# A change to a kernel

A Trainium2 kernel in raw Bass. Each change is traced through the code before it is run; then its result is given, and at the end why.

## The inputs

The reference program's inputs, by name, type and shape:

~~~text
x: float32 [16, 256, 256]
ctx_1024: float32 [16, 77, 256]
L0_attn_w_qkv: float32 [768, 256]
L0_attn_w_out: float32 [256, 256]
L0_attn_b_out: float32 [256]
L0_xattn_Wq: float32 [256, 256]
L0_xattn_bq: float32 [256]
L0_xattn_Wk: float32 [256, 256]
L0_xattn_bk: float32 [256]
L0_xattn_Wv: float32 [256, 256]
L0_xattn_bv: float32 [256]
L0_ffn_ln1_weight: float32 [256]
L0_ffn_ln1_bias: float32 [256]
L0_ffn_ln2_weight: float32 [256]
L0_ffn_ln2_bias: float32 [256]
L0_ffn_qkv_weight: float32 [384, 256]
L0_ffn_proj_weight: float32 [256, 256]
L0_ffn_router_weight: float32 [8, 256]
L0_ffn_moe_w1: float32 [8, 256, 512]
L0_ffn_moe_w2: float32 [8, 512, 256]
~~~

## The kernel

This version passes the check below. Parts that the changes do not touch are left out, as marked.

~~~python
from contextlib import ExitStack
import numpy as np
import concourse.bass as bass
from concourse import mybir
F32 = mybir.dt.float32
F32R = mybir.dt.float32r
BF16 = mybir.dt.bfloat16
I32 = mybir.dt.int32
U32 = mybir.dt.uint32
ALU = mybir.AluOpType
ACT = mybir.ActivationFunctionType
AX = mybir.AxisListType.X
P = 128
B, N, D = 16, 256, 256
TOKENS = B * N
C = D // P
T = N // P
HD = 16
CTX = 77
H, KV = 16, 4
REP = H // KV
NI = 4
SENDS = 3
GROUPS = TOKENS // P // NI
# ... lines 25 to 30 stand in the diff
REGION_START, REGION_KB = 143328, 84
EPS = 1e-5
LOW = -1e38
BIG = 3.4028234663852886e38
class Steps:
    def __init__(self, eng, sem):
        self.eng, self.sem, self.base, self.n = eng, sem, 0, 0
    def mark(self, ins):
        ins.then_inc(self.sem, 1)
        self.n += 1
        return self.base + self.n
    def need(self, value):
        self.eng.wait_ge(self.sem, value)
    def need_apart(self, value):
        wait_apart(self.eng, self.sem, value)
# ... lines 46 to 54 left out
def wait(eng, sem, value):
    if not isinstance(value, int) or value > 0:
        eng.wait_ge(sem, value)
def wait_apart(eng, sem, value):
    eng.wait_ge(sem, value)
# ... lines 60 to 68 left out
    def there(self):
        return not isinstance(self.n, int) or 0 <= self.n < B
def upto(n):
    return min(n, B) if isinstance(n, int) else n
class Memory:
    def __init__(self, nc, stack, prefix):
        self.nc, self.stack, self.prefix = nc, stack, prefix
    def sb(self, name, shape, dt=F32):
        return self.stack.enter_context(self.nc.sbuf_tensor(f"{self.prefix}_{name}", shape, dt))
    def ps(self, name, shape):
        return self.stack.enter_context(self.nc.psum_tensor(f"{self.prefix}_{name}", shape, F32))
    def sem(self, name):
        return self.stack.enter_context(self.nc.semaphore(f"{self.prefix}_{name}"))
# ... lines 82 to 85 left out
        ins = nc.tensor.matmul(out, a_lo, b_hi, start=False, stop=(stop and i == len(pairs) - 1))
    return ins
def layer_norm_stats(steps, nc, rows, stats, mv, to_pool):
    k = rows.shape[1]
    for t in range(k):
        last = steps.mark(nc.vector.bn_stats(stats[:, t, :], rows[:, t, :]))
    steps.need_apart(last)
    for t in range(k):
        ins = nc.vector.bn_aggr(mv[:, t, :], stats[:, t, :])
# ... lines 95 to 97 left out
def context_keys(nc, mem_all, dram, const, kept):
# ... lines 99 to 103 left out
    with ExitStack() as stack:
# ... lines 105 to 112 left out
        wk_in, wq_in, biases_in = m.sem("wk_in"), m.sem("wq_in"), m.sem("biases_in")
        ctx_in = [m.sem(f"ctx_in{i}") for i in range(PIECES)]
        bq_cols, piece_mm = m.sem("bq_cols"), m.sem("piece_mm")
        weights_high, weights_split = m.sem("weights_high"), m.sem("weights_split")
        act_read, dve_read = m.sem("act_read"), m.sem("dve_read")
        w_parts = {SPLIT_AFTER + 2 * c: ("w_qkv", slice(c, c + 1)) for c in range(C)} | {SPLIT_AFTER + 2 * C: ("w_out", slice(0, C))}
        part_in = [m.sem(f"part_in{i}") for i in range(C + 1)]
# ... lines 120 to 124 left out
        with nc.Block() as block:
            @block.sync
            def _(sp):
# ... lines 128 to 137 left out
                sp.dma_start(kept["w_v"][:, :, :], dram["xw_v"]).then_inc(kept["weights_in"], 16)
            @block.scalar
            def _(act):
                act.dma_start(b_k[:, :], dram["xb_k"]).then_inc(biases_in, 16)
                act.dma_start(b_q[:, :], dram["xb_q"]).then_inc(biases_in, 16)
                act.dma_start(kept["b_out"][:, :], dram["b_out"].partition_broadcast(P)).then_inc(kept["weights_in"], 16)
                act.dma_start(kept["b_v"][:, :], dram["xb_v"].partition_broadcast(P)).then_inc(kept["weights_in"], 16)
                act.wait_ge(biases_in, 32)
                for n in range(0, len(pieces), 2):
# ... lines 147 to 152 left out
                    else:
                        ins = nc.scalar.activation(qk[:, o, cols] if kind == "qk" else k_bias[:, cols], src, ACT.Copy)
                    ins.then_inc(act_read, 1)
                    if n in w_parts:
                        name, cs = w_parts[n]
                        act.wait_ge(part_in[(n - SPLIT_AFTER) // 2], 16)
                        nc.scalar.activation(kept[name + "_hi"][:, cs, :], whole[name][:, cs, :], ACT.Copy)\
                            .then_inc(weights_high, 1)
            @block.vector
            def _(dve):
                dve.wait_ge(biases_in, 32)
                nc.vector.tensor_copy(b_q_cols[:, :, :], bcast(b_q[:, :].unsqueeze(2), [P, C, P])).then_inc(bq_cols, 1)
                for n in range(1, len(pieces), 2):
# ... lines 166 to 169 left out
                    if kind == "k":
                        ins = nc.vector.tensor_scalar(k_t[:, o, cols], src, b_k[:, o:o + 1], None, ALU.add)
# ... lines 172 to 203 left out
def two_attentions(nc, mem_all, dram, const, kept, keep):
    with ExitStack() as stack:
# ... lines 206 to 208 left out
        qk, k_bias, weights_in = kept["qk"], kept["k_bias"], kept["weights_in"]
        resid, x2_out = keep["resid"], keep["x2_out"]
# ... lines 211 to 251 left out
        x_tok_in, ctx_in = ([m.sem(f"{n}{i}") for i in range(2)] for n in ("x_tok_in", "ctx_in"))
        s_ready, var_ready, var_done, rstd_ready = (
            [m.sem(f"{n}{i}") for i in range(2)] for n in ("s_ready", "var_ready", "var_done", "rstd_ready"))
        (ones_set, q_mm, kv_mm, sum_mm, num_mm, out_mm, q_exp, kv_act, att_mm, q_ready, k_ready, diag_ready, att_ready, att_high, att_split, x_high,
         x_split,
         bias_added, x1_ready, x1_bv_ready, x1_t_mm, s_mm, p_t_mm, v_mm, o_mm, x1_t_ready, sc_ready, exp_done,
         prob_t_ready, xv_ready, x2_ready, mean_scaled, shift_ready, own_var_step, x2_scale_ready, dve_step) = (m.sem(n) for n in (
# ... lines 259 to 274 left out
        with nc.Block() as block:
            @block.sync
            def _(sp):
# ... lines 278 to 280 left out
                def load_later_weights():
                    for name in ("ln1_w", "ln1_b", "ln2_w", "ln2_b"):
                        sp.dma_start(keep[name][:, :], dram[name]).then_inc(keep["weights_in"], 16)
                    for name in ("w_qkv2", "w_router"):
                        sp.dma_start(keep[name][:, :, :], dram[name]).then_inc(keep["weights_in"], 16)
                    for half in range(2):
                        sp.dma_start(keep["w_proj"][half * P // 2:(half + 1) * P // 2, :, :], dram["w_proj"])\
                          .then_inc(keep["weights_in"], 16)
# ... lines 289 to 304 left out
                def place_rows(k):
                    sp.wait_ge(x2_ready, k.n + 1)
                    sp.wait_ge(x2_scale_ready, k.n + 1)
                    for t in range(T):
                        eighths = slice(t * P // T + k.n, (t + 1) * P // T, B)
                        sp.dma_start(resid[eighths, :, :], x2[k.par][:, t, :]).then_inc(x2_out[k.par], 16)
# ... lines 311 to 322 left out
            def _(pool):
# ... lines 324 to 326 left out
                pool.wait_ge(weights_in, 48)
                def root(which, turns):
                    wait_apart(pool, var_ready[which], turns)
                    nc.gpsimd.tensor_scalar(var[which][:, :], mv[which][:, :, 1], EPS, None, ALU.add).then_inc(var_done[which], 1)
# ... lines 331 to 337 left out
                def step(k):
                    ahead, nxt, pre, old = k.off(2), k.off(1), k.off(-1), k.off(-2)
                    if pre.there:
# ... lines 341 to 343 left out
                        nc.gpsimd.tensor_tensor(x1_bv[pre.par][:, :, :], x1[pre.par][:, :, :],
                                                bcast(b_v[:, :].unsqueeze(1), [P, T, D]), ALU.add).then_inc(x1_bv_ready, 1)
                    if nxt.there:
                        pool.wait_ge(x_tok_in[nxt.par], nxt.turn * 16 + 16)
                        nc.gpsimd.tensor_tensor(x_tok[nxt.par][:, :, :], x_tok[nxt.par][:, :, :],
                                                bcast(b_out[:, :].unsqueeze(1), [P, T, D]), ALU.add).then_inc(bias_added, 1)
                    if ahead.there:
                        x_low(ahead)
                    if old.there:
# ... lines 353 to 362 left out
                        nc.gpsimd.tensor_scalar(own_var[:, :], own_var[:, :], EPS, None, ALU.add).then_inc(own_var_step, 1)
# ... lines 364 to 370 left out
            def _(act):
# ... lines 372 to 376 left out
                def kv_features(k, t):
# ... lines 378 to 383 left out
                    nc.scalar.activation(v[k.par][:, t, :, 0:P], p_kv[t][:, D:2 * D].rearrange("p (c e) -> p c e", c=C),
                                         ACT.Copy).then_inc(kv_act, 1)
                def high_x(k):
                    act.wait_ge(x_t_in[k.par], k.turn * 16 + 16)
                    wait(act, kv_mm, (k.n - 1) * T)
                    nc.scalar.activation(x_hi[k.par][:, :, :], x_t[k.par][:, :, :], ACT.Copy).then_inc(x_high, 1)
                def high_att(k):
                    act.wait_ge(att_mm, k.n + 1)
                    wait(act, out_mm, k.n)
                    nc.scalar.activation(att_hi[:, :, :], p_att[:, :, :], ACT.Copy).then_inc(att_high, 1)
                def x1_t_copy(k):
                    act.wait_ge(x1_t_mm, k.n + 1)
                    wait(act, s_mm, k.n)
                    nc.scalar.activation(x1_t[:, :, :], p_x1[:, :, :], ACT.Copy).then_inc(x1_t_ready, 1)
# ... lines 398 to 403 left out
                def prob_t_copy(k):
                    act.wait_ge(p_t_mm, k.n + 1)
                    wait(act, o_mm, k.n)
                    nc.scalar.activation(prob_t[:, :, :], p_p[0:CTX, 0:T * P].rearrange("p (t n) -> p t n", t=T),
                                         ACT.Copy).then_inc(prob_t_ready, 1)
                def xv_copy(k):
                    act.wait_ge(v_mm, k.n + 1)
                    nc.scalar.activation(xv[:, :], p_v[0:CTX, 0:D], ACT.Copy).then_inc(xv_ready, 1)
# ... lines 412 to 442 left out
            def _(dve):
                steps = Steps(dve, dve_step)
                def q_combine(k):
                    dve.wait_ge(q_exp, k.n + 1)
                    wait(dve, num_mm, k.n - 1)
                    nc.vector.scalar_tensor_tensor(q[k.par][:, :, :].rearrange("p c n -> p (c n)"), e_q[:, :], 1.0, r_q[:, :],
                                                   ALU.min, ALU.add).then_inc(q_ready, 1)
                def k_combine(n):
                    dve.wait_ge(kv_act, n.n * T + T)
                    wait(dve, sum_mm, n.n - 1)
                    nc.vector.scalar_tensor_tensor(k[n.par][:, :, :], e_k[:, :, :], 1.0, r_k[:, :, :],
                                                   ALU.min, ALU.add).then_inc(k_ready, 1)
# ... lines 455 to 466 left out
                def divide(n):
                    dve.wait_ge(num_mm, n.n + 1)
                    products = [p_num[t][:, 0:C * (P + P // HD)].rearrange("p (c e) -> p c e", c=C) for t in range(T)]
                    for t in range(T):
                        last = steps.mark(nc.vector.tensor_scalar(den[:, t, :].rearrange("p (c h) -> p c h", c=C),
                                                                  products[t][:, :, P:], 1e-6, None, ALU.add))
# ... lines 473 to 488 left out
                def sum_1(n):
                    dve.wait_ge(out_mm, n.n + 1)
                    dve.wait_ge(bias_added, n.n + 1)
                    nc.vector.tensor_tensor(s[0][:, :, :], p_out[:, :, :], x_tok[n.par][:, :, :], ALU.add)\
# ... lines 493 to 495 left out
                def sum_2(n):
# ... lines 497 to 501 left out
                    for t in range(T):
                        ins = nc.vector.scalar_tensor_tensor(s[1][:, t, :], p_o[:, t, :], total_rec[:, t:t + 1],
                                                             x1_bv[n.par][:, t, :], ALU.mult, ALU.add)
# ... lines 505 to 520 left out
                def scores(n):
                    dve.wait_ge(s_mm, n.n + 1)
                    wait(dve, exp_done, n.n * T)
                    steps.chain(nc.vector.tensor_tensor(
                        sc[:, :, :], p_s[:, :, 0:CTX],
                        bcast(k_bias[:, bass.ds(n.n * CTX, CTX)].unsqueeze(1), [P, T, CTX]), ALU.add))
# ... lines 527 to 552 left out
            def _(pe):
# ... lines 554 to 563 left out
                def project_kv(n, t):
                    wait(pe, kv_act, (n.n - 1) * T + t + 1)
                    rows = slice(t * P, (t + 1) * P)
                    split_products(nc, p_kv[t][:, :], [
                        ((x_hi[n.par][:, c, rows], x_lo[n.par][:, c, rows]), (w_qkv_hi[:, c, D:], w_qkv_lo[:, c, D:]))
# ... lines 569 to 598 left out
                def project_out(n):
                    pe.wait_ge(att_split, n.n + 1)
                    for t in range(T):
                        rows = slice(t * P, (t + 1) * P)
                        ins = split_products(nc, p_out[:, t, :], [
                            ((att_hi[:, c, rows], att_lo[:, c, rows]), (w_out_hi[:, c, :], w_out_lo[:, c, :]))
# ... lines 605 to 671 left out
                pe.wait_ge(weights_in, 48)
                pe.wait_ge(ones_set, 1)
                pipeline(step, plain_repeat(pe))
class Banks:
    def __init__(self, m, name, banks, order):
        self.banks = banks
        self.full = [m.sem(f"{name}_full{i}") for i in range(len(banks))]
        self.free = [m.sem(f"{name}_free{i}") for i in range(len(banks))]
# ... lines 680 to 685 left out
        bank, turn = self.turn(*what)
# ... lines 687 to 689 left out
        bank, turn = self.turn(*what)
# ... lines 691 to 693 left out
        bank, _ = self.turn(*what)
        return self.banks[bank], self.free[bank]
    def wait_read(self, eng, *what):
        bank, turn = self.turn(*what)
        eng.wait_ge(self.free[bank], turn + 1)
class Region:
    def __init__(self, nc, start, kbytes):
        self.nc, self.start, self.end = nc, start, start + kbytes * 1024
    def place(self, name, kbyte, shape, dt=F32):
        offset = self.start + int(kbyte * 1024)
        assert offset + 4 * int(np.prod(shape[1:])) <= self.end
        return self.nc.alloc_sbuf_tensor_at(f"region_{name}", shape, dt, offset=offset)
def part(words, at, *dims):
    size = int(np.prod(dims))
    names = [f"d{i}" for i in range(len(dims))]
    return words[:, at:at + size].rearrange(f"p ({' '.join(names)}) -> p {' '.join(names)}", **dict(zip(names, dims)))
class ExpertWeights:
    def __init__(self, nc, m, keep, w1_hi, w2_hi):
# ... lines 712 to 715 left out
        self.high_made = {n: m.sem(f"{n}_high") for n in ("w1", "w2")}
        self.split = {n: m.sem(f"{n}_split") for n in ("w1", "w2")}
    def make_high(self, name, e):
        rows = slice(e * self.per[name], (e + 1) * self.per[name])
        self.nc.scalar.activation(self.high[name][:, rows, :], self.keep[name][:, rows, :], ACT.Copy).then_inc(self.high_made[name], 1)
    def make_low(self, dve, name, e):
        dve.wait_ge(self.high_made[name], e + 1)
        rows = slice(e * self.per[name], (e + 1) * self.per[name])
        self.nc.vector.tensor_tensor(self.low[name][:, rows, :], self.keep[name][:, rows, :],
                                     self.high[name][:, rows, :].bitcast(F32), ALU.subtract).then_inc(self.split[name], 1)
# ... lines 726 to 762 left out
def batch_axis_attention(nc, m, dram, const, keep, weights, early):
    BLK = P // B
    HALF = P // 2
    w_qkv, w_proj, w_router, ln1_w, ln1_b, ln2_w, ln2_b = (
        keep[n] for n in ("w_qkv2", "w_proj", "w_router", "ln1_w", "ln1_b", "ln2_w", "ln2_b"))
# ... lines 768 to 770 left out
    rstd_h, shift_h = m.sb("rstd_h", [P, NI]), m.sb("shift_h", [P, NI])
    place = keep["place"]
    xh1 = place("xh1", 28, [P, NI, D])
    xn_t = place("xn_t", 32, [P, C, NI * P])
    q_t = [place(f"q_t{i}", 36 + 4 * i, [P, 2, BLK, REP, B]) for i in range(2)]
    k_diag = [place(f"k_diag{i}", 44 + 4 * i, [P, 2, BLK, KV, B]) for i in range(2)]
    v_turned = place("v_turned", 52, [P, BLK, 2, KV, B])
    v_diag = [place(f"v_diag{i}", 56 + 4 * i, [P, BLK, P]) for i in range(2)]
    prob = [place(f"prob{i}", 64 + 2 * i, [P, 32, B]) for i in range(2)]
    top, total, rec = ([m.sb(f"{n}{i}", [P, 32]) for i in range(2)] for n in ("top", "total", "rec"))
    prob_t = place("prob_t", 68, [P, 2, 4, P])
    o_t = place("o_t", 72, [P, REP, 2, P])
# ... lines 783 to 788 stand in the diff
    shifted = m.sb("shifted", [P, NI, E + 2])
    gate_sum = m.sb("gate_sum", [P, NI])
    gate_rec = m.sb("gate_rec", [P, NI])
    picked = m.sb("picked", [P, NI + 1, E], BF16)
    place = m.sb("place", [P, NI, E])
    masked = m.sb("masked", [P, NI, 2, E])
    hot = m.sb("hot", [P, NI, 2, E])
    slot = m.sb("slot", [P, NI, 2])
    tokens = m.sb("tokens", [P, TILES])
    tail_no = m.sb("tail_no", [P, 1])
    xh2, slot_u, count, experts, segments, one_e, tile_no, tail = (
        keep[n] for n in ("xh2", "slot_u", "count", "experts", "segments", "one_e", "tile_no", "tail"))
    resid, x2_out = keep["resid"], keep["x2_out"]
    def there(g):
        return 0 <= g < GROUPS
    order = []
    for n in range(-2, GROUPS + 1):
        for what, g, parts in (("s", n, 2), ("kv", n + 1, 1), ("q", n + 1, 2), ("p", n, 2), ("x", n + 2, 2), ("o", n, 2),
                               ("v", n + 1, 2), ("a", n, 2), ("h", n - 1, 2)):
            order += [(what, g, i) for i in range(parts) if there(g)]
# ... lines 809 to 815 stand in the diff
    def gpsimd_program(pool):
        done = s["pool_const"]
        nc.gpsimd.iota(experts[:, :], [[1, E]], base=0, channel_multiplier=0,
                       allow_small_or_imprecise_dtypes=True).then_inc(done, 1)
        nc.gpsimd.iota(segments[:, :], [[SEGMENT, E]], base=0, channel_multiplier=0,
                       allow_small_or_imprecise_dtypes=True).then_inc(done, 1)
        nc.gpsimd.memset(picked[:, NI, :], 0.0).then_inc(done, 1)
        nc.gpsimd.memset(count[:, :], 0.0).then_inc(done, 1)
        nc.gpsimd.memset(one_e[:, :], 1.0).then_inc(done, 1)
        nc.gpsimd.memset(tail[:, :], 0.0).then_inc(done, 1)
        nc.gpsimd.iota(tail_no[:, :], [[0, 1]], base=2 * TOKENS, channel_multiplier=1,
                       allow_small_or_imprecise_dtypes=True).then_inc(done, 1)
# ... lines 828 to 830 left out
                       allow_small_or_imprecise_dtypes=True).then_inc(done, 1)
        pool.wait_ge(done, 9)
        nc.gpsimd.memset(tail[:, D + 1:D + 3], -1.0).then_inc(done, 1)
        nc.gpsimd.tensor_copy(tail[:, D:D + 1], tail_no[:, :]).then_inc(done, 1)
        steps = Steps(pool, s["pool_step"])
        def root(g):
            wait_apart(pool, s["h_var"], g + 1)
            steps.chain(nc.gpsimd.tensor_scalar(var[:, :], mv_h[:, :, 1], EPS, None, ALU.add))
            wait(pool, s["xh2_ready"], g)
            steps.chain(nc.gpsimd.tensor_tensor(rstd_h[:, :], var[:, :], const["minus_half"][:, :], ALU.pow))
            steps.chain(nc.gpsimd.tensor_tensor(mean[:, :], mv_h[:, :, 0], rstd_h[:, :], ALU.mult))
            nc.gpsimd.tensor_scalar(shift_h[:, :], mean[:, :], -1.0, None, ALU.mult).then_inc(s["h_rstd"], 1)
# ... lines 843 to 858 stand in the diff
        root(GROUPS - 1)
# ... lines 860 to 866 stand in the diff
        for e in early:
            weights.make_high("w1", e)
        for par in range(2):
            act.wait_ge(x2_out[par], B // 2 * T * 16)
        def first_rows(g):
            if g >= 1:
                for c in range(C):
                    bank_of.wait_full(act, "x", g - 1, c)
            for u in range(NI):
                rows = resid[:, g * NI + u, :]
                ins = nc.scalar.activation(xh1[:, u, :], rows[:, 0:D], ACT.Identity, scale=rows[:, D:D + 1])
            ins.then_inc(s["xh1_ready"], 1)
        def second_rows(g):
# ... lines 880 to 884 left out
            for u in range(NI):
                ins = nc.scalar.activation(xh2[g % SENDS][:, u, 0:D], h_rows[:, u, :], ACT.Identity,
                                           bias=shift_h[:, u:u + 1], scale=rstd_h[:, u:u + 1])
            ins.then_inc(s["xh2_ready"], 1)
        def turned(g, what, out, scale, bias, ready):
            for c in range(C):
                bank, free = bank_of.read(act, what, g, c)
                nc.scalar.activation(out[:, c], bank[:, :], ACT.Identity, bias=bias[:, c:c + 1], scale=scale[:, c:c + 1])\
                  .then_inc(free, 1)
        def x_turned(g):
            if g >= 1:
                for j in range(2):
# ... lines 897 to 903 stand in the diff
            if g >= 2:
                for i in range(2):
                    bank_of.wait_full(act, "s", g - 2, i)
            for r in range(2):
                ins = nc.scalar.activation(
                    q_t[g % 2][:, :, :, 2 * j + r, :],
                    bank[:, r * 256:(r + 1) * 256].rearrange("p (i b t) -> p i b t", i=2, b=BLK), ACT.Copy, scale=HD ** -0.5)
            ins.then_inc(free, 1)
        def exponential(g, i):
            act.wait_ge(s["shift_done"], 2 * g + i + 1)
            nc.scalar.activation(prob[i][:, :, :], prob[i][:, :, :], ACT.Exp).then_inc(s["exp_done"], 1)
        def prob_turned(g, i):
# ... lines 916 to 919 left out
            nc.scalar.activation(prob_t[:, i, :, :], bank[:, :].rearrange("p (b n) -> p b n", n=P), ACT.Copy)\
              .then_inc(free, 1)
        def values(g, j):
            bank, free = bank_of.read(act, "v", g, j)
            if g >= 2:
                for y in range(2):
                    bank_of.wait_full(act, "o", g - 2, y)
            nc.scalar.activation(v_diag[g % 2][:, 4 * j:4 * j + 4, :], bank[:, :].rearrange("p (b n) -> p b n", n=P),
                                 ACT.Copy).then_inc(free, 1)
        def outputs(g, y):
            bank, free = bank_of.read(act, "o", g, y)
            if g >= 1:
                for i in range(2):
# ... lines 933 to 938 stand in the diff
        for n in range(-2, GROUPS):
            if there(n - 2):
                h_turned(n - 2)
            if there(n):
                exponential(n, 0)
                exponential(n, 1)
            if there(n + 2):
                first_rows(n + 2)
# ... lines 947 to 952 stand in the diff
            if there(n + 2):
                x_turned(n + 2)
            if there(n):
                outputs(n, 0)
                outputs(n, 1)
            if there(n + 1):
                values(n + 1, 0)
                values(n + 1, 1)
            if there(n - 2):
                gates(n - 2)
# ... lines 963 to 973 stand in the diff
        nc.scalar.activation(gelu_sample[:, :], one_e[:, :], ACT.Gelu_apprx_tanh)
        for e in range(4, E):
            weights.make_high("w2", e)
    def vector_program(dve):
        steps = Steps(dve, s["dve_step"])
        def second_statistics(g):
            wait(dve, s["h_rstd"], g)
            steps.need(added[g])
            layer_norm_stats(steps, nc, h_rows, stats_h, mv_h, s["h_var"])
        def keys(g):
            bank_of.wait_full(dve, "kv", g, 0)
            bank = bank_of.banks[bank_of.turn("kv", g, 0)[0]]
# ... lines 986 to 1020 left out
        def normalise_prob(g, i):
            dve.wait_ge(s["exp_done"], 2 * g + i + 1)
            steps.chain(nc.vector.tensor_reduce(total[i][:, :], prob[i][:, :, :], AX, ALU.add))
            steps.chain(nc.vector.reciprocal(rec[i][:, :], total[i][:, :]))
            nc.vector.tensor_tensor(prob[i][:, :, :], prob[i][:, :, :],
                                    bcast(rec[i][:, :].unsqueeze(2), [P, 32, B]), ALU.mult).then_inc(s["prob_ready"], 1)
        added = {}
        def add(g, i):
            bank, free = bank_of.read(dve, "a", g, i)
            wait(dve, s["keep_done"], 2 * g)
            wait(dve, s["xh2_ready"], g)
            h = h_rows[:, :, :].rearrange("p (y i) d -> p y i d", i=2)[:, :, i, :]
            x = resid[:, g * NI:(g + 1) * NI, 0:D].rearrange("p (y i) d -> p y i d", i=2)[:, :, i, :]
            added[g] = steps.mark(nc.vector.tensor_tensor(h, bank[:, :].rearrange("p (y d) -> p y d", y=2), x, ALU.add))
# ... lines 1035 to 1046 stand in the diff
            leader = best[:, :, 0:1]
            wait(dve, s["slots_ready"], g)
            steps.mark(nc.vector.tensor_tensor(shifted[:, :, 0:E], logits[:, :, :], bcast(leader, [P, NI, E]),
                                               ALU.subtract))
            steps.need(steps.mark(nc.vector.tensor_tensor(shifted[:, :, E:E + 2], best[:, :, 0:2],
                                                          bcast(leader, [P, NI, 2]), ALU.subtract)))
            dve.sem_inc(s["shifted_ready"], 1)
            for u in range(NI):
                last = steps.mark(nc.vector.max_index(best_at[:, u, :], best[:, u, :], logits[:, u, :]))
            steps.need(last)
            rows = xh2[g % SENDS]
            chosen = rows[:, :, D + 1:D + 3]
            steps.mark(nc.vector.tensor_copy(rows[:, :, D:D + 1], tokens[:, g * NI:(g + 1) * NI].unsqueeze(2)))
            steps.chain(nc.vector.tensor_copy(chosen, best_at[:, :, 0:2]))
            for k in range(2):
                last = steps.mark(nc.vector.tensor_tensor(hot[:, :, k, :], bcast(chosen[:, :, k:k + 1], [P, NI, E]),
                                                          bcast(experts[:, :].unsqueeze(1), [P, NI, E]), ALU.is_equal))
            steps.need(last)
            nc.vector.tensor_tensor(picked[:, 0:NI, :], hot[:, :, 0, :], hot[:, :, 1, :], ALU.add)\
                .then_inc(s["picked_ready"], 1)
        def route_slots(g):
            dve.wait_ge(s["gates_exp"], g + 1)
            steps.chain(nc.vector.tensor_reduce(gate_sum[:, :], shifted[:, :, 0:E], AX, ALU.add))
            steps.chain(nc.vector.reciprocal(gate_rec[:, :], gate_sum[:, :]))
# ... lines 1071 to 1077 stand in the diff
            steps.chain(nc.vector.tensor_tensor(place[:, :, :], place[:, :, :],
                                                bcast(segments[:, :].unsqueeze(1), [P, NI, E]), ALU.add))
            steps.chain(nc.vector.tensor_tensor(masked[:, :, :, :], bcast(place[:, :, :].unsqueeze(2), [P, NI, 2, E]),
                                                hot[:, :, :, :], ALU.mult))
            steps.chain(nc.vector.tensor_reduce(slot[:, :, :], masked[:, :, :, :], AX, ALU.add))
            nc.vector.tensor_copy(slot_u[g % SENDS][:, :, :], slot[:, :, :]).then_inc(s["slots_ready"], 1)
        for e in early:
            weights.make_low(dve, "w1", e)
        for par in range(2):
            dve.wait_ge(x2_out[par], B // 2 * T * 16)
        for n in range(-1, GROUPS):
            if there(n):
                score_top(n, 0)
                score_top(n, 1)
                normalise_prob(n, 0)
                normalise_prob(n, 1)
            if there(n + 1):
                keys(n + 1)
# ... lines 1096 to 1101 stand in the diff
                    route_slots(n - 2)
            if there(n):
                add(n, 0)
                add(n, 1)
            if there(n - 2) and n < GROUPS - 1:
                route_slots(n - 2)
# ... lines 1108 to 1113 stand in the diff
        route_slots(GROUPS - 1)
    def tensor_program(pe):
        ident = const["identity"]
        pe.wait_ge(keep["weights_in"], 128)
        def turn_rows(g, what, ready, rows):
            pe.wait_ge(ready, g + 1)
            for c in range(C):
                bank, full = bank_of.fill(pe, what, g, c)
                for u in range(NI):
                    ins = nc.tensor.transpose(bank[:, u * P:(u + 1) * P], rows[:, u, c * P:(c + 1) * P], ident[:, :])
                ins.then_inc(full, 1)
        def project(g):
# ... lines 1126 to 1135 left out
            features(bank[:, 0:256], REP)
            features(bank[:, 256:512], REP + 1).then_inc(full, 1)
# ... lines 1138 to 1161 left out
        def turn_prob(g, i):
            pe.wait_ge(s["prob_ready"], 2 * g + i + 1)
            bank, full = bank_of.fill(pe, "p", g, i)
            for b2 in range(4):
                ins = nc.tensor.transpose(bank[:, b2 * P:(b2 + 1) * P],
                                          prob[i][:, b2 * 8:(b2 + 1) * 8, :].rearrange("p n t -> p (n t)"), ident[:, :])
            ins.then_inc(full, 1)
        def turn_values(g):
            pe.wait_ge(s["v_turned"], g + 1)
            for j in range(2):
                bank, full = bank_of.fill(pe, "v", g, j)
                for b in range(4):
                    ins = nc.tensor.transpose(bank[:, b * P:(b + 1) * P],
                                              v_turned[:, 4 * j + b, :, :, :].rearrange("p i k t -> p (i k t)"), ident[:, :])
# ... lines 1176 to 1190 left out
        def attended(g):
            for y in range(2):
                bank_of.wait_read(pe, "o", g, y)
            fills = [bank_of.fill(pe, "a", g, i) for i in range(2)]
            for y in range(2):
                for r in range(REP):
                    for i, (bank, full) in enumerate(fills):
                        half = slice(HALF * i, HALF * (i + 1))
                        ins = nc.tensor.matmul(bank[:, y * D:(y + 1) * D], o_t[half, r, y, :], w_proj[half, r, :],
                                               start=(r == 0), stop=(r == REP - 1))
                        if (y, r) == (1, REP - 1):
                            ins.then_inc(full, 1)
# ... lines 1203 to 1217 stand in the diff
                                       bcast(picked[:, u:u + 1, :], [P, NI - u, E]), start=False, stop=(u == NI - 1))
            ins.then_inc(s["place_mm"], 1)
        for n in range(-2, GROUPS):
            last = n == GROUPS - 1
            if there(n):
                scores(n)
            if there(n + 1):
                project(n + 1)
            if there(n - 2):
                route(n - 2)
            if there(n):
                turn_prob(n, 0)
# ... lines 1230 to 1235 stand in the diff
                turn_values(n + 1)
            if last:
                count_places(n - 2)
            if there(n):
                attended(n)
            if there(n - 1):
                turn_rows(n - 1, "h", s["xh2_ready"], xh2[(n - 1) % SENDS])
# ... lines 1243 to 1251 stand in the diff
    count, experts, segments, one_e, tile_no = (keep[n] for n in ("count", "experts", "segments", "one_e", "tile_no"))
    n_tiles, up_to, before = m.sb("n_tiles", [P, E]), m.sb("up_to", [P, E]), m.sb("before", [P, E])
    tail_row, tail_i = m.sb("tail_row", [P, E]), m.sb("tail_i", [P, E], I32)
    count_i, tiles_i = m.sb("count_i", [P, E], I32), m.sb("tiles_i", [P, E], I32)
    place, xh2 = keep["place"], [rows[:, :, :].rearrange("p u d -> p (u d)") for rows in keep["xh2"]]
    wide, tables = place("wide", 68, [P, MOE_TILES, E]), place("tables", 70.25, [P, 6, MOE_TILES])
    hot_t, en_small = place("hot_t", 72, [P, MOE_TILES, E]), place("en_small", 74.25, [P, 22 * 4])
    skip_f, own_f, row_at, expert_f = (tables[:, i, :] for i in range(4))
    expert_i, first_i = (tables[:, i, :].bitcast(I32) for i in (4, 5))
    w1, w2 = keep["w1"], keep["w2"]
    w1_hi, w2_hi, w1_lo, w2_lo = weights.high["w1"], weights.high["w2"], weights.low["w1"], weights.low["w2"]
    xm = [part(xh2[0], i * ROW, ROW) for i in range(2)]
# ... lines 1264 to 1266 left out
    hid = [keep["w_proj"][:, 2 * i:2 * i + 2, :].rearrange("p r d -> p (r d)") for i in range(2)]
# ... lines 1268 to 1280 left out
    s = {n: m.sem(n) for n in names}
    xm_in = [m.sem(f"xm_in{i}") for i in range(2)]
    ym_out = [m.sem(f"ym_out{i}") for i in range(2)]
# ... lines 1284 to 1294 left out
    var_ready, var_done, rstd_ready, shift_ready, out_ready = (
        m.sem(n) for n in ("var_ready", "var_done", "rstd_ready", "shift_ready", "out_ready"))
    y_in = [m.sem(f"y_in{i}") for i in range(DEPTH)]
    out_stored = [m.sem(f"out_stored{i}") for i in range(2)]
# ... lines 1299 to 1307 left out
    def end_pool(pool):
        for j, (first, wide) in enumerate(TURNS):
# ... lines 1310 to 1312 left out
            nc.gpsimd.tensor_scalar(en_var[par][:, 0:wide], en_mv[par][:, 0:wide, 1], EPS, None, ALU.add)\
# ... lines 1314 to 1318 left out
    def end_vector(dve, steps):
# ... lines 1320 to 1326 left out
        dve.wait_ge(keep["keep_done"], GROUPS * 2)
        for j, (first, wide) in enumerate(TURNS):
            i, par = j % DEPTH, j % 2
            rows, more = y_rows[:, i, 0, 0:wide, :], y_rows[:, i, 1, 0:wide, :]
            dve.wait_ge(y_in[i], (j // DEPTH + 1) * 32)
            steps.chain(V.tensor_tensor(rows, rows, more, ALU.add))
            steps.chain(V.tensor_tensor(rows, rows, keep["resid"][:, first:first + wide, 0:D], ALU.add))
            wait(dve, shift_ready, j - 1)
            layer_norm_stats(steps, nc, rows, en_stats[par], en_mv[par], var_ready)
# ... lines 1336 to 1366 left out
    def sync_program(sp):
# ... lines 1368 to 1372 left out
        for i in range(SENDS):
            sp.wait_ge(keep["scattered"][i], (GROUPS + SENDS - 1 - i) // SENDS * NI * 2 * 16)
# ... lines 1375 to 1401 left out
    def scalar_program(act):
        act.wait_ge(keep["keep_done"], GROUPS * 2)
# ... lines 1404 to 1414 left out
        def hid_high(t, par):
            wait(act, s["y_mm"], t - 1)
            for half, cs in enumerate(HALVES):
                act.wait_ge(s["t_mm"], 2 * t + half + 1)
                nc.scalar.activation(hid_hi[par][:, cs, :], p_t[half], ACT.Copy).then_inc(s["hid_high"], 1)
# ... lines 1420 to 1433 left out
    def vector_program(dve):
        V = nc.vector
        steps = Steps(dve, s["dve_step"])
        def tile_table():
            steps.chain(V.tensor_scalar(count_i[:, :], count[:, :], float(P - 1), None, ALU.add))
            steps.chain(V.tensor_scalar(tiles_i[:, :], count_i[:, :], 7, None, ALU.logical_shift_right))
            steps.chain(V.tensor_copy(n_tiles[:, :], tiles_i[:, :]))
            steps.chain(V.tensor_tensor_scan(up_to[:, :], one_e[:, :], n_tiles[:, :], 0.0, ALU.mult, ALU.add))
            steps.chain(V.tensor_tensor(before[:, :], up_to[:, :], n_tiles[:, :], ALU.subtract))
            steps.chain(V.tensor_tensor(tail_row[:, :], count[:, :], segments[:, :], ALU.add))
# ... lines 1444 to 1447 left out
            steps.chain(V.tensor_reduce(expert_f[:, :], wide[:, :, :], AX, ALU.add))
# ... lines 1449 to 1451 left out
            for table, out in ((before, skip_f), (count, own_f)):
                steps.chain(V.tensor_tensor(wide[:, :, :], hot_t[:, :, :], bcast(table[:, :].unsqueeze(1), wide_shape), ALU.mult))
                steps.chain(V.tensor_reduce(out[:, :], wide[:, :, :], AX, ALU.add))
            steps.chain(V.tensor_tensor(skip_f[:, :], tile_no[:, :], skip_f[:, :], ALU.subtract))
            steps.chain(V.scalar_tensor_tensor(skip_f[:, :], skip_f[:, :], float(P), own_f[:, :], ALU.mult, ALU.min))
            steps.chain(V.scalar_tensor_tensor(row_at[:, :], expert_f[:, :], float(SEGMENT), skip_f[:, :],
                                               ALU.mult, ALU.add))
# ... lines 1459 to 1463 left out
        def gates_and_homes(t, par):
# ... lines 1465 to 1468 left out
            steps.chain(V.scalar_tensor_tensor(home_f[par][:, :], hit[:, 1:2], float(TOKENS), token[par][:, 0:1],
                                               ALU.mult, ALU.add))
            V.tensor_tensor(gate[par][:, :], hit_gate[:, 0:1], hit_gate[:, 1:2], ALU.add)\
# ... lines 1472 to 1581 left out
def constants(nc, m, dram):
# ... lines 1583 to 1594 left out
    step, dve_step = m.sem("const_step"), m.sem("const_dve_step")
    with nc.Block() as block:
# ... lines 1597 to 1618 left out
        def _(dve):
# ... lines 1620 to 1624 left out
            steps.chain(nc.vector.tensor_scalar(limit[:, :], limit[:, :], -1.0, -LOW, ALU.add, ALU.mult))
# ... lines 1626 to 1628 left out
            steps.chain(nc.vector.tensor_tensor(const["own_kv"][:, :], head_mask[:, 0:KV], head_mask[:, KV:2 * KV], ALU.add))
    return const
def decoder_kernel(nc, dram):
    with ExitStack() as stack:
        m = Memory(nc, stack, "all")
        def scratch(name, shape):
            return nc.dram_tensor(name, shape, F32, kind="Internal").ap()
        rows = "(t p) d -> p t d"
        dram = dict(dram)
        dram["x_rows"] = dram["x"].rearrange(rows, p=P)
        dram["moe_w1_rows"] = dram["moe_w1"].rearrange("p e c f -> p (e c) f")
        dram["moe_w2_rows"] = dram["moe_w2"].rearrange("p e k h -> p (e k) h")
        dram["dispatched"] = scratch("dispatched", [E * SEGMENT, ROW])
        dram["results"] = scratch("results", [2 * TOKENS + P, D])
        dram["results_of"] = [dram["results"][k * TOKENS:(k + 1) * TOKENS, :].rearrange("(p i) d -> p i d", p=P)
                              for k in range(2)]
        dram["out_group"] = dram["out"].rearrange("(t b i) d -> b t i d", t=B, b=P // B)
        const = constants(nc, m, dram)
# ... lines 1647 to 1653 stand in the diff
            kept = {"w_qkv_hi": n.sb("w_qkv_hi", [P, C, 3 * D], F32R), "w_qkv_lo": n.sb("w_qkv_lo", [P, C, 3 * D], F32R),
                    "w_out_hi": n.sb("w_out_hi", [P, C, D], F32R), "w_out_lo": n.sb("w_out_lo", [P, C, D], F32R),
                    "w_v": n.sb("w_v", [P, C, D]),
                    "x_t": [n.sb(f"x_t{i}", [P, C, N]) for i in range(2)], "x_t_in": [n.sem(f"x_t_in{i}") for i in range(2)],
                    "b_out": n.sb("b_out", [P, D]), "b_v": n.sb("b_v", [P, D]), "qk": n.sb("qk", [P, C, B * CTX]),
                    "k_bias": n.sb("k_bias", [P, B * CTX]), "weights_in": n.sem("weights_in")}
            context_keys(nc, m, dram, const, kept)
            two_attentions(nc, m, dram, const, kept, keep)
        keep |= {
            "xh2": [m.sb(f"xh2{i}", [P, NI, ROW]) for i in range(SENDS)],
            "slot_u": [m.sb(f"slot_u{i}", [P, NI, 2], U32) for i in range(SENDS)],
            "count": m.sb("count", [P, E]),
# ... lines 1666 to 1670 left out
            "scattered": [m.sem(f"scattered{i}") for i in range(SENDS)],
        }
        second_half(nc, dram, const, keep)
def kernel(x, ctx_1024, L0_attn_w_qkv, L0_attn_w_out, L0_attn_b_out, L0_xattn_Wq, L0_xattn_bq, L0_xattn_Wk, L0_xattn_bk,
           L0_xattn_Wv, L0_xattn_bv, L0_ffn_ln1_weight, L0_ffn_ln1_bias, L0_ffn_ln2_weight, L0_ffn_ln2_bias,
           L0_ffn_qkv_weight, L0_ffn_proj_weight, L0_ffn_router_weight, L0_ffn_moe_w1, L0_ffn_moe_w2):
    from concourse import bacc
    from concourse.bass_utils import run_bass_kernel_spmd
    def dense(a):
        return np.ascontiguousarray(a)
    def features_first(a):
        return dense(np.asarray(a).T.reshape(C, P, -1).transpose(1, 0, 2))
    def columns(a):
        return dense(np.asarray(a).reshape(C, P).T)
    def heads_by_turn(rows):
        return rows.reshape(KV, REP, HD, D).transpose(1, 0, 2, 3).reshape(H * HD, D)
    x_rows = np.asarray(x).reshape(TOKENS, D)
    arrays = {
        "x": dense(x_rows),
        "x_t": features_first(x_rows),
        "w_qkv": features_first(L0_attn_w_qkv),
        "w_out": features_first(L0_attn_w_out),
        "b_out": dense(L0_attn_b_out),
        "ctx_t": features_first(np.asarray(ctx_1024).reshape(-1, D)),
        "xw_q": dense(np.asarray(L0_xattn_Wq).reshape(C, P, D).transpose(1, 0, 2)),
        "xw_k": features_first(L0_xattn_Wk),
        "xw_v": features_first(L0_xattn_Wv),
        "xb_q": columns(L0_xattn_bq),
        "xb_k": columns(L0_xattn_bk),
        "xb_v": dense(L0_xattn_bv),
# ... lines 1701 to 1707 stand in the diff
        "ln1_b": columns(L0_ffn_ln1_bias),
        "ln2_w": columns(L0_ffn_ln2_weight),
        "ln2_b": columns(L0_ffn_ln2_bias),
    }
    nc = bacc.Bacc("TRN2", target_bir_lowering=False, num_devices=1)
    dram = {
        name: nc.dram_tensor(f"in_{name}_dram", a.shape, mybir.dt.from_np(a.dtype), kind="ExternalInput").ap()
        for name, a in arrays.items()
    }
    dram["out"] = nc.dram_tensor("out_0_dram", (TOKENS, D), F32, kind="ExternalOutput").ap()
    decoder_kernel(nc, dram)
    r = run_bass_kernel_spmd(nc, [{f"in_{name}_dram": a for name, a in arrays.items()}], core_ids=[0])
    return r.results[0]["out_0_dram"].reshape(B, N, D)
~~~

## The check

Each version is built for the chip and then run in the instruction-level simulator with its race detector on. The run must end, and the outputs must be finite and agree with the reference within bounds. A version can fail by a data race, a semaphore race, a deadlock, NaN or inf, wrong values, a read of memory that it has not written, or a refusal by the build. The simulator fills memory that was never written with NaN and refuses most reads of bytes that still belong to an earlier tile.

## Change 1, to the kernel above

~~~diff
--- before.py
+++ after.py
@@ -25,6 +25,7 @@
 TILES = TOKENS // P
 E, F = 8, 512
 K4 = F // P
+QUARTER = P // 4
 SEGMENT = TOKENS + P
 ROW = D + 5
 MOE_TILES = 2 * TOKENS // P + E - 1
@@ -783,6 +784,7 @@
     h_rows = place("h_rows", 76, [P, NI, D])
     xh2_t = place("xh2_t", 80, [P, C, NI, P])
     gelu_sample = m.sb("gelu_sample", [P, E])
+    logits_t = m.sb("logits_t", [P, P])
     logits = m.sb("logits", [P, NI, E])
     best = m.sb("best", [P, NI, 8])
     best_at = m.sb("best_at", [P, NI, 8], U32)
@@ -809,7 +811,7 @@
     bank_of = Banks(m, "bank", keep["banks"][:7], order)
     p_r = keep["banks"][7]
     names = ("pool_const h_var h_rstd xh1_ready k_ready v_turned shift_done exp_done prob_ready "
-             "h_ready keep_done xh2_ready logits_mm shifted_ready gates_exp picked_ready place_mm slots_ready "
+             "h_ready keep_done xh2_ready router_mm logits_t logits_mm shifted_ready gates_exp picked_ready place_mm slots_ready "
              "pool_step dve_step").split()
     s = {n: m.sem(n) for n in names}
     keep["keep_done"] = s["keep_done"]
@@ -843,16 +845,10 @@
         def scatter(g, tiles):
             wait_apart(pool, s["slots_ready"], g + 1)
             send_rows(nc, dram, keep, g, tiles)
-        def residual(g):
-            pool.wait_ge(s["h_ready"], 2 * g + 2)
-            for i in range(2):
-                rows = resid[:, g * NI + 2 * i:g * NI + 2 * i + 2, 0:D]
-                nc.gpsimd.tensor_tensor(rows, rows, h_rows[:, 2 * i:2 * i + 2, :], ALU.add).then_inc(s["keep_done"], 1)
         for n in range(1, GROUPS):
             if there(n - 3):
                 scatter(n - 3, range(0, 3))
             root(n - 1)
-            residual(n - 1)
             if there(n - 3):
                 scatter(n - 3, range(3, NI))
         scatter(GROUPS - 3, range(0, 3))
@@ -860,7 +856,6 @@
         scatter(GROUPS - 3, range(3, NI))
         scatter(GROUPS - 2, range(NI))
         scatter(GROUPS - 1, range(NI))
-        residual(GROUPS - 1)
     def scalar_program(act):
         act.wait_ge(keep["weights_in"], 128)
         act.wait_ge(keep["experts_in"], 32 * B)
@@ -897,7 +892,7 @@
                     bank_of.wait_full(act, "q", g - 1, j)
             turned(g, "x", xn_t, ln1_w, ln1_b, None)
         def h_turned(g):
-            wait(act, s["logits_mm"], g)
+            wait(act, s["router_mm"], g)
             turned(g, "h", xh2_t[:, :, :, :].rearrange("p c u n -> p c (u n)"), ln2_w, ln2_b, None)
         def queries(g, j):
             bank, free = bank_of.read(act, "q", g, j)
@@ -933,6 +928,10 @@
                     bank_of.wait_full(act, "a", g - 1, i)
             nc.scalar.activation(o_t[:, :, y, :].rearrange("p r (b t) -> p b r t", b=BLK),
                                  bank[:, :].rearrange("p (b r t) -> p b r t", b=BLK, r=REP), ACT.Copy).then_inc(free, 1)
+        def router_out(g):
+            act.wait_ge(s["router_mm"], g + 1)
+            wait(act, s["logits_mm"], g)
+            nc.scalar.activation(logits_t[:, :], p_r[:, 0:P], ACT.Copy).then_inc(s["logits_t"], 1)
         def gates(g):
             act.wait_ge(s["shifted_ready"], g + 1)
             nc.scalar.activation(shifted[:, :, :], shifted[:, :, :], ACT.Exp).then_inc(s["gates_exp"], 1)
@@ -947,6 +946,8 @@
             if there(n + 1):
                 queries(n + 1, 0)
                 queries(n + 1, 1)
+            if there(n - 2):
+                router_out(n - 2)
             if there(n):
                 prob_turned(n, 0)
                 prob_turned(n, 1)
@@ -963,11 +964,13 @@
             if there(n - 1):
                 second_rows(n - 1)
         h_turned(GROUPS - 2)
+        router_out(GROUPS - 2)
         gates(GROUPS - 2)
         second_rows(GROUPS - 1)
         weights.make_high("w1", E - 1)
         weights.make_high("w2", 0)
         h_turned(GROUPS - 1)
+        router_out(GROUPS - 1)
         for e in range(1, 4):
             weights.make_high("w2", e)
         gates(GROUPS - 1)
@@ -1035,12 +1038,17 @@
             steps.need(added[g])
             dve.sem_inc(free, 1)
             dve.sem_inc(s["h_ready"], 1)
+        def residual(g):
+            dve.wait_ge(s["h_ready"], 2 * g + 2)
+            for i in range(2):
+                rows = resid[:, g * NI + 2 * i:g * NI + 2 * i + 2, 0:D]
+                nc.vector.tensor_tensor(rows, rows, h_rows[:, 2 * i:2 * i + 2, :], ALU.add).then_inc(s["keep_done"], 1)
         def route_pick(g):
             if g == 0:
                 dve.wait_ge(s["pool_const"], 11)
             dve.wait_ge(s["logits_mm"], g + 1)
             steps.need_apart(steps.mark(nc.vector.tensor_copy(logits[:, :, :],
-                                                              p_r[:, 0:NI * E].rearrange("p (u e) -> p u e", e=E))))
+                                                              p_r[:, P:2 * P].rearrange("p (u e) -> p u e", u=NI)[:, :, 0:E])))
             for u in range(NI):
                 last = steps.mark(nc.vector.max(best[:, u, :], logits[:, u, :]))
             steps.need_apart(last)
@@ -1071,7 +1079,7 @@
             steps.mark(nc.vector.tensor_tensor(xh2[g % SENDS][:, :, D + 3:D + 5], shifted[:, :, E:E + 2],
                                                bcast(gate_rec[:, :].unsqueeze(2), [P, NI, 2]), ALU.mult))
             dve.wait_ge(s["place_mm"], g + 1)
-            places = p_r[:, NI * E:(2 * NI + 1) * E].rearrange("p (u e) -> p u e", e=E)
+            places = p_r[:, 2 * P:2 * P + (NI + 1) * E].rearrange("p (u e) -> p u e", e=E)
             steps.chain(nc.vector.tensor_tensor(place[:, :, :], places[:, 0:NI, :],
                                                 bcast(count[:, :].unsqueeze(1), [P, NI, E]), ALU.add))
             steps.mark(nc.vector.tensor_tensor(count[:, :], places[:, NI, :], count[:, :], ALU.add))
@@ -1096,6 +1104,7 @@
                 values(n + 1)
             if there(n - 1):
                 second_statistics(n - 1)
+                residual(n - 1)
             if there(n - 2):
                 route_pick(n - 2)
                 if n == GROUPS - 1:
@@ -1108,6 +1117,7 @@
         second_statistics(GROUPS - 1)
         route_pick(GROUPS - 2)
         route_slots(GROUPS - 2)
+        residual(GROUPS - 1)
         weights.make_low(dve, "w1", E - 1)
         weights.make_low(dve, "w2", 0)
         route_pick(GROUPS - 1)
@@ -1203,15 +1213,19 @@
         def route(g):
             for c in range(C):
                 bank_of.wait_read(pe, "h", g, c)
+            wait(pe, s["logits_t"], g)
+            for c in range(C):
+                for u in range(NI):
+                    ins = nc.tensor.matmul(p_r[u * QUARTER:(u + 1) * QUARTER, 0:P], w_router[:, c, :], xh2_t[:, c, u, :],
+                                           start=(c == 0), stop=(c == C - 1))
+            ins.then_inc(s["router_mm"], 1)
+        def turn_logits(g):
+            pe.wait_ge(s["logits_t"], g + 1)
             wait(pe, s["slots_ready"], g)
-            for u in range(NI):
-                for c in range(C):
-                    ins = nc.tensor.matmul(p_r[:, u * E:(u + 1) * E], xh2_t[:, c, u, :], w_router[:, c, :],
-                                           start=(c == 0), stop=(c == C - 1))
-            ins.then_inc(s["logits_mm"], 1)
+            nc.tensor.transpose(p_r[:, P:2 * P], logits_t[:, :], ident[:, :]).then_inc(s["logits_mm"], 1)
         def count_places(g):
             pe.wait_ge(s["picked_ready"], g + 1)
-            places = p_r[:, NI * E:(2 * NI + 1) * E]
+            places = p_r[:, 2 * P:2 * P + (NI + 1) * E]
             nc.tensor.matmul(places, prefix[:, :], picked[:, :, :].rearrange("p u e -> p (u e)"), start=True, stop=False)
             for u in range(NI):
                 ins = nc.tensor.matmul(places[:, (u + 1) * E:(NI + 1) * E], ones[:, :],
@@ -1230,6 +1244,8 @@
                 turn_prob(n, 1)
             if there(n + 2):
                 turn_rows(n + 2, "x", s["xh1_ready"], xh1)
+            if there(n - 2):
+                turn_logits(n - 2)
             if there(n):
                 outputs(n)
             if there(n + 1):
@@ -1243,9 +1259,11 @@
             if there(n - 2) and not last:
                 count_places(n - 2)
         route(GROUPS - 2)
+        turn_logits(GROUPS - 2)
         count_places(GROUPS - 2)
         turn_rows(GROUPS - 1, "h", s["xh2_ready"], xh2[(GROUPS - 1) % SENDS])
         route(GROUPS - 1)
+        turn_logits(GROUPS - 1)
         count_places(GROUPS - 1)
     return {"gpsimd": gpsimd_program, "scalar": scalar_program, "vector": vector_program, "tensor": tensor_program}
 def experts(nc, m, dram, const, keep, weights):
@@ -1647,7 +1665,7 @@
         keep = {"resid": m.sb("resid", [P, TILES, D + 1]), "x2_out": [m.sem(f"x2_out{i}") for i in range(2)],
                 "w1": m.sb("w1", [P, E * C, F]), "w2": m.sb("w2", [P, E * K4, D]), "experts_in": m.sem("experts_in"),
                 "w_qkv2": m.sb("w_qkv2", [P, C, (REP + 2) * KV * HD]),
-                "w_proj": m.sb("w_proj", [P, REP, D]), "w_router": m.sb("w_router", [P, C, E]), "weights_in": m.sem("weights_in")}
+                "w_proj": m.sb("w_proj", [P, REP, D]), "w_router": m.sb("w_router", [P, C, QUARTER]), "weights_in": m.sem("weights_in")}
         keep |= {name: m.sb(name, [P, C]) for name in ("ln1_w", "ln1_b", "ln2_w", "ln2_b")}
         with ExitStack() as attention_stack:
             n = Memory(nc, attention_stack, "shared")
@@ -1701,7 +1719,7 @@
         "w_qkv2": features_first(np.concatenate([heads_by_turn(np.asarray(L0_ffn_qkv_weight)[:H * HD]),
                                                  np.asarray(L0_ffn_qkv_weight)[H * HD:]])),
         "w_proj": dense(heads_by_turn(np.asarray(L0_ffn_proj_weight).T).reshape(REP, KV * HD, D).transpose(1, 0, 2)),
-        "w_router": features_first(L0_ffn_router_weight),
+        "w_router": features_first(np.concatenate([L0_ffn_router_weight, np.zeros((QUARTER - E, D), np.float32)])),
         "moe_w1": dense(np.asarray(L0_ffn_moe_w1).reshape(E, C, P, F).transpose(2, 0, 1, 3)),
         "moe_w2": dense(np.asarray(L0_ffn_moe_w2).reshape(E, K4, P, D).transpose(2, 0, 1, 3)),
         "ln1_w": columns(L0_ffn_ln1_weight),
~~~

### Trace

1. The hunks in order.
 - `QUARTER` = 32.
 - New SBUF `logits_t` [P, P].
 - New semaphores `router_mm` and `logits_t`.
 - `residual` leaves the gpsimd program.
 - `h_turned` waits on `router_mm`.
 - New scalar step `router_out`, called in the loop and twice in the tail.
 - `residual` joins the vector program; `route_pick` reads `p_r[:, P:2*P]`; places move to columns 256 to 295.
 - Calls of `residual` are added after `second_statistics` and in the tail.
 - `route` becomes eight matmuls into four partition quarters; `turn_logits` is new; `count_places` uses the new columns; calls are added.
 - `w_router` grows to [P, C, 32], on chip and on the host.

2. Shapes of the router matmul. Stationary `w_router[:, c, :]` is 128 by 32, moving `xh2_t[:, c, u, :]` is 128 by 128, and the output is 32 by 128 at partitions 0, 32, 64, 96. These start partitions are legal column tiles. The host array is 8 + 24 = 32 rows of 256, so `features_first` gives [128, 2, 32], matching the tile. All 128 rows of columns 0 to 127 are written, the padding as zeros.

3. Do the interleaved groups destroy each other's sums? With c outside, u=0..3 all start at c=0 and add at c=1. The Trainium skill's PSUM page says a starting matmul clears bits over the bank in only the quadrants it writes, and groups in different quadrants are independent. Each u has its own quadrant, so the sums are right. The places group in `count_places` opens and adds without another matmul between, so its bits survive too.

4. The transpose puts router row 32u+e in column 128+32u+e of each token partition. `rearrange("p (u e) -> p u e", u=NI)[:, :, 0:E]` takes eight of each 32. Places end at 256+40 = 296, within 512 columns. Values agree with the old layout.

5. `logits_t` SBUF reuse: `router_out(g)` waits `logits_mm` >= g, which is the transpose of g-1 having finished. `turn_logits(g)` waits `logits_t` >= g+1. The bytes are written before read. `xh2_t` reuse: `h_turned(g)` waits `router_mm` >= g, the last reader of g-1. Closed.

6. `residual` on Vector. For n=1: `second_statistics(0)`, `residual(0)` waits `h_ready` >= 2, both raised by `add(0, 0)` and `add(0, 1)` in the previous trip; two increments bring `keep_done` to 2; `add(1, 0)` waits `keep_done` >= 2. A middle trip n=10: `residual(9)` needs 20 and leaves 20; `add(10, i)` waits 20. Last: `residual(GROUPS-1)` brings it to 2*GROUPS, the value `end_vector` awaits. It writes resid columns 0 to D of group g only, whose `add` reads have completed by `h_ready`. No self-wait precedes its increment.

7. Deadlock? In trip n the Tensor queue is scores, project, route(n-2), turn_prob(n), x turns, turn_logits(n-2). Scalar has h_turned(n-2), exponentials, first rows, queries, router_out(n-2), prob_turned. Route needs only h_turned from the front of that trip; turn_prob needs the exponentials and normalisation, which precede `route_pick`; turn_logits needs router_out, which sits behind queries(n+1), fed by project(n+1), issued before. `slots_ready` >= n-2 for turn_logits comes from route_slots(n-3), in the previous Vector trip. At n = GROUPS-1 route_slots(n-2) stands before add(n), and count_places(n-2) before attended(n). In the tail, each router_out precedes its gates. No cycle appears.

8. Bank 7 (`p_r`) between engines. Scalar reads columns 0 to 127 in router_out(g) after `router_mm` >= g+1; the next Tensor write, turn_logits(g), waits `logits_t` >= g+1. Vector reads the logits in route_pick(g); its completion precedes `picked_ready`, which count_places(g) awaits. Those pairs are ordered.

9. Does anything order Vector's reads of places with the next route? Before, `wait(pe, s["slots_ready"], g)` stood in `route` ahead of every write. Now it stands in `turn_logits`, and `route(g)` waits only for the h reads and `wait(pe, s["logits_t"], g)`. The `logits_t` value g comes from router_out(g-1), far before route_slots(g-1). So the direct wait for the places reader is gone. For g=5: Tensor trip 6 ends with count_places(4), raising `place_mm` to 5. Trip 7 runs scores(7), project(8), route(5). Vector meanwhile runs route_slots(4) at the end of its trip 6, reading `places` twice.

10. Could an indirect wait close it? With 17 fills a trip over 7 banks (taking the banks in rotation, since the lines of `turn` are left out), s0 of trip 7 waits for o1 of trip 6, and the last q fill waits for a1(6). That is freed inside add(6, 1), which Vector runs before route_slots(4). keys(7) and values(7) precede it as well. The h path: second_rows(5) needs `h_rstd` 6, from Pool's root(5), which waits for second_statistics(5), also in Vector's trip 6 before route_slots(4). gates(4) needs `shifted_ready` from route_pick(4), again before. h_turned(5) needs `router_mm` 5 and the h fill, issued by Tensor before count_places(4). The left-out lines of second_rows, scores and project are not guessed; no printed wait reaches `slots_ready` 5 before route(5).

11. Are those accesses a conflict though the columns differ? Tensor writes columns 0 to 127 on all four quadrants; Vector reads 256 to 295 on all four. The skill's PSUM page says two engines on one bank and quadrant collide whatever the address, and asks for guarding by bank. The pair therefore counts. The same pair occurs at g=1 first, against route_slots(0), and in the tail at route(GROUPS-1) against route_slots(GROUPS-2), where `slots_ready` is again awaited only afterwards.

12. Space: 512 bytes for `logits_t` and 192 for `w_router`; the total below the fixed region cannot be formed from the printed lines. Growth is small.

13. Weighing: layout, values, residual and queue order hold. The exposed fault is route(g) writing bank 7 with no order against route_slots(g-1) reading it, from g=1 onward. Long score work may separate them in time, yet no semaphore does. The forecast is a PSUM bank conflict reported as a data race; the remaining doubt is an ordering wait in unprinted lines.

Verdict before the run: it fails with a data race (chance of passing: 27 in 100).

### Result

The version failed with a data race.

~~~text
PsumBankConflict: PSUM bank conflict (core 0): PE WRITE(half_bank7) and the earlier DVE READ(half_bank7) both use PSUM bank 7, partitions 0-31, and nothing orders them: the earlier instruction is DVE instruction #617 and engine PE is only synchronized with DVE instructions through #612.
Prior Instruction I-4113 : DVE TensorTensor wait:S[ba_dve_step]>=75 out=[dt.float32@all_count_set:[[8, 128], [1, 8]]] in=[dt.float32@half_bank7_set+288:[[512, 128], [1, 8]], dt.float32@all_count_set:[[8, 128], [1, 8]]] op=AluOpType.add  update:S[ba_dve_step]++1
Current Instruction I-5900 :  PE Matmult wait:S[ba_logits_t]>=1 out=[dt.float32@half_bank7_set:[[512, 32], [1, 128]]] in=[dt.float32@region_xh2_t_2545_set:[[1024, 128], [1, 128]], dt.float32@all_w_router_set:[[64, 128], [1, 32]]] start_tensor_calc=True stop_tensor_calc=False tile_size=(128, 32) tile_position=(0, 0) 
~~~

## Trying a fix

Step 9 found this fault: `S[ba_logits_t]>=1` marks `route(1)`, and offset 288 = 256 + 4 * 8 is the `count` update in `route_slots(0)`, DVE #617. `slots_ready` must be awaited before the first router matmul, since that also orders `turn_logits`, next in the same queue.

~~~diff
--- before.py
+++ after.py
@@ -1215,4 +1215,5 @@
                 bank_of.wait_read(pe, "h", g, c)
             wait(pe, s["logits_t"], g)
+            wait(pe, s["slots_ready"], g)
             for c in range(C):
                 for u in range(NI):
@@ -1222,5 +1223,4 @@
         def turn_logits(g):
             pe.wait_ge(s["logits_t"], g + 1)
-            wait(pe, s["slots_ready"], g)
             nc.tensor.transpose(p_r[:, P:2 * P], logits_t[:, :], ident[:, :]).then_inc(s["logits_mm"], 1)
         def count_places(g):
~~~

`slots_ready` reaches g only after `route_slots(g - 1)` has read both parts of the places, so `route(g)` can no longer meet them. The earlier wait could block the Tensor queue, but it stands where the passing kernel had it, and `route_slots(g - 1)` needs only `count_places(g - 1)` and `gates(g - 1)`, both ahead of it. The later bank 7 pairs have waits. The doubt is a second fault, in the moved `residual` or in left-out lines. Chance of passing: 88 in 100.

The patched version passed the check.

The run confirms that no reported fault remains; the patched version was not run on a chip. The patch cures the fault. It gives up the overlap with `route_slots(g - 1)` of `route(g)`. The head of `route`, before the h waits, would serve too. "next in the same queue" is false in the loop: `turn_prob` and the x turns stand between. "needs only" is false too: in the loop `route_slots` also stands behind `add` on Vector.

## Why change 1 failed

The deciding rule is bank × 32-partition quadrant, whatever the address; the Trainium skill's PSUM page states it. Before the change, `wait(pe, s["slots_ready"], g)` stood ahead of every matmul in `route` and protected both reads of the places.

By that page, overlap on a chip ends in status 1004 and mostly wrong data for the reader. Whether the two would overlap in time is not run.

The trace in hindsight. The forecast was right. Steps 9 to 11 decided it: the moved wait, the search for an indirect one, and the bank rule, with "The same pair occurs at g=1 first, against route_slots(0)".

Step 10 rested on left-out lines: the rotation of `turn`, and parts of `second_rows`, `scores` and `project`. The first result settles for g=1 that they add no order. `GROUPS` is 4096 / 128 / 4 = 8, so three details are false: step 6 has no trip 10 or `residual(9)`, trip 7 in step 9 runs no `project(8)`, and so it has no q fill for step 10 to wait on. The verdict does not rest on them.

Step 8 left one pair unnamed: the Scalar read in `router_out(g)` against the Vector reads in `route_slots(g-1)`, which the same page also counts as a collision. In the loop `exponential(n, 0)` stands ahead of `router_out(n - 2)` on Scalar and waits for `shift_done`. If the left-out `score_top(n, 0)` raises it, as its place in the code suggests, that orders the pair, since `score_top(n, 0)` follows `route_slots(n - 3)` on Vector. In the tail no printed wait does so in the failing version, so the pair is likely open there (not run). The patch closes it everywhere, because `router_mm` then follows `slots_ready` >= g. The patched version's pass settles, for the simulator, step 7's deadlock question.

To carry over. When one engine step is split in two and its waits are shared out, check that the first half is still ordered, by its own wait or through another, after every other engine's last access to the PSUM bank and quadrants it writes, even where the columns differ.
